# A change to a kernel

A Trainium2 kernel in raw Bass. Each change is traced through the code before it is run; then its result is given, and at the end why.

## The inputs

The reference program's inputs, by name, type and shape:

~~~text
x: float32 [1, 128, 256]
ctx_1024: float32 [1, 12544, 256]
mask_BxSxS2_bf0: bool [1, 128, 12544]
L0_xattn_Wq: float32 [256, 256]
L0_xattn_bq: float32 [256]
L0_xattn_Wk: float32 [256, 256]
L0_xattn_bk: float32 [256]
L0_xattn_Wv: float32 [256, 256]
L0_xattn_bv: float32 [256]
L0_attn_Wqvk: float32 [256, 768]
L0_attn_Wo: float32 [256, 256]
L0_ffn_w_gate: float32 [768, 256]
L0_ffn_w_up: float32 [768, 256]
L0_ffn_w_down: float32 [256, 768]
~~~

## The kernel

This version passes the check below. Parts that the changes do not touch are left out, as marked.

~~~python
import concourse.bass as bass
from concourse import mybir
from contextlib import ExitStack
H = 16
HD = 16
D = H * HD
Q = 128
SK = 12544
F = 768
P = 128
DC = D // P
KT = SK // P
T = 7
NB = KT // T
BK = T * P
HK = BK // 2
HT = H // DC
PR = H // 2
# ... lines 19 to 21 left out
VW = HD + 1
# ... lines 23 to 29 left out
GROUPS = [range(g + w * UP[0], g + UP[0] + w * UP[1]) for g in range(0, T * PR, sum(UP)) for w in range(2)]
UNITS = len(GROUPS)
SLOTS_P = 4
# ... lines 33 to 41 left out
FT = F // P
FH = F // 2
# ... lines 44 to 46 left out
WARM = (15, 13, 8, 10, 14, 18, 6, 2)
def perceiver_layer(nc: bass.Bass, x_d, ctx_d, maskn_d, maskt_d, wqn_d, wqr_d, bqn_d, bqr_d, wk_d, bk_d, wv_d, bv_d,
# ... lines 49 to 55 left out
    with ExitStack() as stack_of_contexts:
        enter = stack_of_contexts.enter_context
        def sb(name, shape, dt=f32):
            return enter(nc.sbuf_tensor(name, shape, dt))
        def sem(name):
            return enter(nc.semaphore(name))
# ... lines 62 to 79 left out
        wq_rest = middle[:, SK // 4:SK // 4 + DC * PR * P - FT * D]
        probs = [area[:, n * UP[0] * 2 * Q:(UP[0] + n * UP[1]) * 2 * Q] for area in (middle, late) for n in range(2)]
        v_in = sb("v_in", [P, 2 * T * H * VW])
# ... lines 83 to 86 left out
        down_w = sb("down_w", [P, FT * D])
# ... lines 88 to 91 left out
        wqvk = sb("wqvk", [P, DC, 3 * D])
        wo = sb("wo", [P, DC, D])
# ... lines 94 to 97 left out
        eye = sb("eye", [P, P])
        head_mask = sb("head_mask", [P, HT])
        row_mask = sb("row_mask", [P, 6])
        causal = sb("causal", [P, P])
        causal_b = sb("causal_b", [P, P], bf16)
        big_eye = sb("big_eye", [P, P], bf16)
        eye_b = sb("eye_b", [P, P], bf16)
        neg_max = sb("neg_max", [P, H], bf16)
        zeros_b = sb("zeros_b", [P, 512], bf16)
# ... lines 107 to 112 left out
        xn = sb("xn", [P, D])
        xt = sb("xt", [P, DC, Q])
        block_max = sb("block_max", [P, 2, H])
        row_max = sb("row_max", [P, H])
        peak = sb("peak", [P, 2])
# ... lines 118 to 124 left out
        ps_a = enter(nc.psum_tensor("ps_a", [P, 7, 512], f32))
        ps_k = enter(nc.psum_tensor("ps_k", [P, 512], f32))
        ps_v = ps_a[:, 6, :]
        UNIT_BANK = (0, UP[0] // 2)
        attended = ps_k[:, :]
        ps_x = ps_a[:, 4, :]
        turn_banks = (ps_v, ps_a[:, 5, :], ps_k[:, :], ps_a[:, 0, :])
        x_in, eye_in, wqn_in, bq_in, masks_in, rows_in = (
            sem(n) for n in ("x_in", "eye_in", "wqn_in", "bq_in", "masks_in", "rows_in"))
        wkv_in, bk_in, bv_in, mask_all_in, attn_w_in, ffn_w_in = (
            sem(n) for n in ("wkv_in", "bk_in", "bv_in", "mask_all_in", "attn_w_in", "ffn_w_in"))
        ctx_in = sem("ctx_in")
        mask_in = [sem(f"mask_in{i}") for i in range(2)]
        mask_t_in = [sem(f"mask_t_in{i}") for i in range(2)]
        hi_stored = [[sem(f"hi_stored{i}{m}") for m in range(DC)] for i in range(2)]
        lo_stored = [sem(f"lo_stored{m}") for m in range(DC)]
        v_stored = [sem(f"v_stored{i}") for i in range(2)]
        stack_in = [sem(f"stack_in{i}") for i in range(2)]
        v_back = [sem(f"v_back{i}") for i in range(2)]
        out_stored = sem("out_stored")
        consts_set, row_mask_clear, wq_spread = (sem(n) for n in ("consts_set", "row_mask_clear", "wq_spread"))
        ctx_hi_ready, ctx_split, w_split = sem("ctx_hi_ready"), sem("ctx_split"), sem("w_split")
        high_chunk, low_context = sem("high_chunk"), sem("low_context")
        max_copied, run_taken = sem("max_copied"), sem("run_taken")
        k_projected, v_projected, v_evacuated = (sem(n) for n in ("k_projected", "v_projected", "v_evacuated"))
# ... lines 150 to 161 stand in the diff
        self_scored, self_shifted, self_exp, probs_turned, self_attended = (
            sem(n) for n in ("self_scored", "self_shifted", "self_exp", "probs_turned", "self_attended"))
        even_copied, odd_copied = sem("even_copied"), sem("odd_copied")
        wv_ready, wv_turned, wv_copied, wo_done = sem("wv_ready"), sem("wv_turned"), sem("wv_copied"), sem("wo_done")
        peak_ready, peak_spread = sem("peak_ready"), sem("peak_spread")
        ffn_projected, gate_ready, sig_ready = sem("ffn_projected"), sem("gate_ready"), sem("sig_ready")
        up_scale_ready, up_shifted, up_clipped, up_unshifted, both_scales_ready, up_scaled = (
            sem(n) for n in ("up_scale_ready", "up_shifted", "up_clipped", "up_unshifted", "both_scales_ready", "up_scaled"))
        o_ready, o_turned, o0_copied, o1_copied, down_done, result_ready = (
            sem(n) for n in ("o_ready", "o_turned", "o0_copied", "o1_copied", "down_done", "result_ready"))
        dve_steps = sem("dve_steps")
        s_probs = middle[:, 0:H * Q].rearrange("p (h k) -> p h k", h=H)
        s_probs_t = middle[:, H * Q:2 * H * Q].rearrange("p (h q) -> p h q", h=H)
        w_blocks = w_raw.rearrange("p (n b) -> p n b", b=BLOCK)
        ffn_wt = w_raw[:, DC * F:].rearrange("p (w c o) -> p w c o", w=2, c=DC)
        down_wt = down_w[:, :].rearrange("p (t o) -> p t o", t=FT)
        q2_pad = late[:, 0:H * Q].rearrange("p (h q) -> p h q", h=H)
        k2_t = late[:, H * Q:H * Q + DC * Q].rearrange("p (m k) -> p m k", m=DC)
        v2_sb = late[:, 2304:2304 + H * VW].rearrange("p (h w) -> p h w", h=H)
        sums_sb = late[:, 2688:3200]
# ... lines 182 to 185 left out
        hidden = late[:, 3 * F:4 * F]
        hidden_t = middle[:, 0:F].rearrange("p (t q) -> p t q", t=FT)
        def wq_rows(c, first, end):
            at, end = (c * PR + first) * P, (c * PR + end) * P
            return down_w[:, at:end] if at < FT * D else wq_rest[:, at - FT * D:end - FT * D]
# ... lines 191 to 197 left out
        def _(sp):
# ... lines 199 to 202 left out
            sp.dma_start(eye[:], eye_d).then_inc(eye_in, 16)
# ... lines 204 to 208 left out
            sp.dma_start(mask_all.rearrange("p (b k) -> p b k", b=NB), maskn_d.rearrange("b p k -> p b k")).then_inc(mask_all_in, 16)
# ... lines 210 to 213 left out
            for slot in range(STRIDE):
                sp.dma_start(bqr[slot::STRIDE, :], bqr_d[0:2 * HD, :]).then_inc(rows_in, 16)
                if slot:
                    sp.dma_start(row_mask[slot::STRIDE, 0:2], pairmask_d[0:2 * HD, :]).then_inc(rows_in, 16)
            sp.dma_start(row_mask[SLOTS::STRIDE, 2:4], pairmask_d[0:2 * HD, :]).then_inc(rows_in, 16)
            sp.dma_start(bv[:], bv_d).then_inc(bv_in, 16)
            sp.dma_start(wqvk[:], wqvk_d).then_inc(attn_w_in, 16)
            sp.dma_start(wo[:], wo_d).then_inc(attn_w_in, 16)
# ... lines 222 to 232 left out
            with sp.Fori(1, NB // 2) as i:
# ... lines 234 to 237 left out
            def load_keys(b, par):
                for m in range(DC):
                    for slot in range(1, STRIDE):
                        src = (k_lo_d if slot == 2 else k_hi_d)[b, m]
                        sp.dma_start(k_stack[slot::STRIDE, par, m * PR // 2:(m + 1) * PR // 2, :].bitcast(f32),
                                     src.rearrange("(p r) k -> r p k", r=2 * HD)).then_inc(stack_in[par], 16)
            def load_values(b, par):
                sp.dma_start(v_in[:, par * T * H * VW:(par + 1) * T * H * VW], v_d[b]).then_inc(v_back[par], 16)
# ... lines 246 to 262 left out
            for m in range(DC):
                for par in range(2):
                    sp.wait_ge(hi_stored[par][m], 16 * NB // 2)
                sp.wait_ge(lo_stored[m], 16 * NB)
            for par in range(2):
                sp.wait_ge(v_stored[par], 16 * NB // 2)
            sp.wait_ge(lo_ready, NB * DC * 2)
            sp.wait_ge(row_max_ready, NB + 1)
# ... lines 271 to 273 left out
            with sp.Fori(1, NB // 2) as i:
                for par in range(2):
                    b = i * 2 + par
                    sp.wait_ge(scored, (b - 1) * UNITS)
                    load_keys(b, par)
                    sp.wait_ge(prob_slots_free, (b - 1) * UNITS + SLOTS_P)
# ... lines 280 to 282 left out
        def _(pool):
# ... lines 284 to 291 left out
            def split_context(s, par, first):
                pool.wait_ge(ctx_hi_ready, s + 1)
                for n in range(PIECES):
                    if not first:
                        pool.wait_ge(run_taken, (s - 2) * NA + VIA_ACT.index(PIECE_AFTER[n]) + 1)
                    c, half = n // 2, slice(n % 2 * HK, (n % 2 + 1) * HK)
                    nc.gpsimd.tensor_tensor(ctx_lo[:, par, c, half], ctx_t[:, c * BK:(c + 1) * BK][:, half],
                                            ctx_hi[:, par, c, half].bitcast(f32), ALU.subtract).then_inc(ctx_split, 1)
# ... lines 300 to 331 left out
            pool.wait_ge(v_projected, NB * NV)
            pool.wait_ge(ctx_split, NB * PIECES)
            nc.gpsimd.memset(k_stack[SR:SR + 1, 1, :, :].bitcast(f32), 1.0).then_inc(consts_set, 1)
            pool.wait_ge(max_scored, NB * H)
            for b in range(2):
                pool.wait_ge(mask_in[b], NB * 8)
                pool.dma_start(mask_b[:, b, :], maskt_d[b].bitcast(u8)).then_inc(mask_t_in[b], 16)
            with pool.Fori(1, NB // 2) as i:
                for par in range(2):
                    b = i * 2 + par
                    pool.wait_ge(mask_t_in[par], i * 16)
                    pool.wait_ge(scored, (b - 1) * UNITS)
                    pool.dma_start(mask_b[:, par, :], maskt_d[b].bitcast(u8)).then_inc(mask_t_in[par], 16)
        @block.scalar
        def _(act):
            def high_context(s, par):
                act.wait_ge(ctx_in, s * 16 + 16)
                nc.scalar.copy(ctx_hi[:, par].rearrange("p c k -> p (c k)"), ctx_t).then_inc(ctx_hi_ready, 1)
            act.wait_ge(ctx_in, 16)
            nc.scalar.copy(ctx_hi[:, 0, 0, :], ctx_t[:, 0:BK]).then_inc(high_chunk, 1)
            nc.scalar.copy(ctx_hi[:, 0, 1, :], ctx_t[:, BK:2 * BK]).then_inc(ctx_hi_ready, 1)
            act.wait_ge(wqn_in, 16)
            for rows, pairs in ((wq_rows(0, 0, PR), wqn[:, 0, :]), (wq_rows(1, 0, PR // 2), wqn[:, 1, 0:D // 2]),
                                (wq_rows(1, PR // 2, PR), wqn[:, 1, D // 2:])):
                nc.scalar.copy(rows.rearrange("p (n s) -> p n s", s=STRIDE),
                               pairs.unsqueeze(2).to_broadcast([P, pairs.shape[1], STRIDE])).then_inc(wq_spread, 1)
            act.wait_ge(bk_in, 16)
            act.wait_ge(consts_set, 5)
            def evacuate_keys(s, par, m, n, first):
# ... lines 361 to 363 left out
                nc.scalar.activation(k_hi[:, par, m, n * HK:(n + 1) * HK], ps_k[:, 0:HK], ACT.Identity,
                                     bias=bk[:, m:m + 1]).then_inc(hi_ready, 1)
            def evacuate_values(s, par, k):
                act.wait_ge(v_projected, s * NV + k + 1)
                tiles = V_TILES[k]
                nc.scalar.copy(v_new[:, par, tiles[0]:tiles[-1] + 1, :, 0:HD],
                               ps_v[:, 0:len(tiles) * D].rearrange("p (t h d) -> p t h d", t=len(tiles), h=H)
                               ).then_inc(v_evacuated, 1)
            def copy_scores(s, par, h):
                k = VIA_ACT.index(h)
                act.wait_ge(max_scored, s * H + h + 1)
                scores = ps_a[:, 2 * BUFFER[par][h]:2 * BUFFER[par][h] + 2, 0:HK]
                if isinstance(s, int) and s == 0:
                    nc.scalar.copy(running(h).rearrange("p (n k) -> p n k", n=2), scores).then_inc(run_taken, 1)
                else:
                    act.wait_ge(run_taken, s * NA + k - 1)
                    nc.scalar.copy(staged[:, (par * NA + k) % 2, :].rearrange("p (n k) -> p n k", n=2),
# ... lines 381 to 404 left out
            with act.Fori(1, NB // 2 - 1) as i:
                evacuate(i * 2, 0, False)
                evacuate(i * 2 + 1, 1, False)
            evacuate(NB - 2, 0, False)
            evacuate(NB - 1, 1, False, last=True)
            for h in range(LAG, H):
                if h in VIA_ACT:
                    copy_scores(NB - 1, 1, h)
            act.wait_ge(max_rows_ready, 1)
            act.wait_ge(q_spread, 8)
            nc.scalar.mul(q_stack[SR:SR + 1, 0:PR // 2, :, :].rearrange("p a b q -> p (a b q)"),
                          ps_a[SR:SR + 1, 0:2, :].rearrange("p a q -> p (a q)"), 1.0).then_inc(max_rows_set, 1)
            for par in range(2):
                act.wait_ge(v_stored[par], 16 * NB // 2)
            with act.Fori(0, NB // 2) as i:
                for u in range(2 * UNITS):
                    n = i * 2 * UNITS + u
                    act.wait_ge(scored, n + 1)
                    act.wait_ge(prob_slots_free, n + 1)
                    width = len(GROUPS[u % UNITS]) * 2 * Q
# ... lines 425 to 434 stand in the diff
                               turn_banks[g]).then_inc(odd_copied, 1)
            for g in range(4):
                act.wait_ge(self_shifted, g + 1)
                if g % 2 == 0:
                    for k in range(4):
                        h = 4 * g + k
                        last = nc.scalar.activation(s_probs[:, h, :], ps_a[:, g, k * Q:(k + 1) * Q], ACT.Exp,
                                                    bias=block_max[:, 1, h:h + 1], scale=1.0 / D ** 0.5)
                else:
                    last = nc.scalar.activation(s_probs[:, 4 * g:4 * g + 4, :], s_probs[:, 4 * g:4 * g + 4, :], ACT.Exp,
                                                scale=1.0 / D ** 0.5)
# ... lines 446 to 451 stand in the diff
            nc.scalar.activation(sig, gate_q, ACT.Sigmoid, scale=65536.0).then_inc(sig_ready, 1)
            act.wait_ge(up_scale_ready, 1)
            nc.scalar.activation(up_q.rearrange("p (n f) -> p n f", n=2), ps_a[:, 0:2, 0:FH], ACT.Identity,
                                 bias=magic[:, 0:1], scale=small[:, 13:14]).then_inc(up_shifted, 1)
            act.wait_ge(up_clipped, 1)
            nc.scalar.activation(up_q, up_q, ACT.Identity, bias=magic[:, 1:2]).then_inc(up_unshifted, 1)
            act.wait_ge(up_unshifted, 1)
            act.wait_ge(both_scales_ready, 1)
            nc.scalar.activation(up_q, up_q, ACT.Copy, scale=small[:, 14:15]).then_inc(up_scaled, 1)
            act.wait_ge(o_turned, 1)
            nc.scalar.activation(hidden_t[:, 0:3, :].rearrange("p t q -> p (t q)"), turn_banks[0][:, 0:3 * Q],
                                 ACT.Identity, bias=magic[:, 1:2]).then_inc(o0_copied, 1)
# ... lines 464 to 466 left out
        def _(dve):
# ... lines 468 to 472 left out
            def layernorm(src):
# ... lines 474 to 483 left out
                return nc.vector.tensor_scalar(xn[:], src, stats[:, 8:9], small[:, 5:6], ALU.subtract, ALU.mult)
            def copy_turned(nth, psum):
                dve.wait_ge(transposed, nth)
                nc.vector.tensor_copy(xt[:, :, :].rearrange("p c q -> p (c q)"), psum).then_inc(transposed_copied, 1)
            nc.vector.memset(row_mask[:], 0.0).then_inc(row_mask_clear, 1)
            dve.wait_ge(x_in, 16)
            layernorm(x0[:]).then_inc(normed, 1)
            dve.wait_ge(wkv_in, 32)
            link(nc.vector.tensor_copy(w_hi[:, :, :, :].rearrange("p w c n -> p (w c n)"), w_kv))
            copy_turned(1, ps_a[:, 0, 0:D])
# ... lines 494 to 501 left out
            def low_keys(s, par, m, n):
                half = slice(n * HK, (n + 1) * HK)
# ... lines 504 to 506 left out
                nc.vector.scalar_tensor_tensor(k_lo[:, m, half], ps_k[:, 0:HK], bk[:, m:m + 1],
                                               k_hi[:, par, m, half].bitcast(f32), ALU.add,
                                               ALU.subtract).then_inc(lo_ready, 1)
            dve.wait_ge(q_projected, 1)
            for m in range(DC):
                link(nc.vector.tensor_scalar(x3[:, m * Q:(m + 1) * Q], ps_a[:, 1, m * Q:(m + 1) * Q], bqn[:, m:m + 1],
                                             HD ** -0.5, ALU.add, ALU.mult))
            low_keys(0, 0, 0, 0)
            for m in range(DC):
                last = nc.vector.tensor_tensor(
                    q_pad[:, m * HT:(m + 1) * HT, :],
                    x3[:, m * Q:(m + 1) * Q].unsqueeze(1).to_broadcast([P, HT, Q]),
                    head_mask[:, :].unsqueeze(2).to_broadcast([P, HT, Q]), ALU.mult)
# ... lines 520 to 525 left out
            nc.vector.tensor_scalar(flag_i[0:1, 0:1], ps_a[0:1, 5, 0:1], 0.0, None, ALU.is_gt).then_inc(flag_ready, 1)
            dve.wait_ge(eye_in, 16)
            nc.vector.tensor_scalar(big_eye[:], eye[:], BIG, None, ALU.mult)
            nc.vector.tensor_copy(eye_b[:], eye[:])
            nc.vector.tensor_copy(causal_b[:], causal[:])
# ... lines 531 to 535 left out
            link(nc.vector.tensor_scalar(bqr[:], bqr[:], HD ** -0.5, None, ALU.mult))
            nc.vector.scalar_tensor_tensor(qr, ps_a[:, 2:4, :].rearrange("p a (b q) -> p (a b) q", q=Q), HD ** -0.5,
                                           bqr[:].unsqueeze(2).to_broadcast([P, PR, Q]), ALU.mult,
                                           ALU.add).then_inc(q_copied, 1)
            def maximum(s, par, h):
# ... lines 541 to 546 left out
                else:
                    taken = h - sum(a < h for a in VIA_ACT)
                    dve.wait_ge(max_scored, s * H + h + 1)
                    nc.vector.tensor_reduce(block_max[:, par, taken:taken + 1], ps_a[:, 2 * BUFFER[par][h]:2 * BUFFER[par][h] + 2, 0:HK],
# ... lines 551 to 566 left out
            with dve.Fori(1, NB // 2) as i:
                step(i * 2, 0)
                step(i * 2 + 1, 1)
            for h in range(LAG, H):
                maximum(NB - 1, 1, h)
            for tiles, at in ((run_early, ND), (run_middle, ND + 2), (run_late[:, :, :], ND + 6)):
# ... lines 573 to 577 left out
                link(nc.vector.tensor_reduce(row_max[:, at:at + tiles.shape[1]], tiles[:, :, 0:2 * width], AX.X, ALU.max))
# ... lines 579 to 581 left out
            nc.vector.tensor_scalar(q_stack[SR:SR + 1, PR // 2:PR, :, :].rearrange("p a b q -> p (a b q)"),
                                    ps_a[SR:SR + 1, 2:4, :].rearrange("p a q -> p (a q)"), 1.0, None,
                                    ALU.mult).then_inc(max_rows_set, 1)
            dve.wait_ge(ffn_w_in, 48)
            scale_b = w_scale[:, :].unsqueeze(2).to_broadcast([P, WN // BLOCK, BLOCK])
            rec_b = w_rec[:, :].unsqueeze(2).to_broadcast([P, WN // BLOCK, BLOCK])
            link(nc.vector.tensor_reduce(w_scale[:], w_blocks, AX.X, ALU.max, apply_absolute_value=True))
            link(nc.vector.tensor_scalar(w_scale[:], w_scale[:], 1.0 / 7.0, 1e-12, ALU.mult, ALU.max))
            link(nc.vector.reciprocal(w_rec[:], w_scale[:]))
            link(nc.vector.tensor_tensor(w_blocks, w_blocks, rec_b, ALU.mult))
            link(nc.vector.tensor_scalar(w_raw, w_raw, MAGIC, MAGIC, ALU.add, ALU.subtract))
            link(nc.vector.tensor_scalar(w_raw, w_raw, 7.0, -8.0, ALU.min, ALU.max))
            link(nc.vector.tensor_tensor(w_blocks, w_blocks, scale_b, ALU.mult))
            link(nc.vector.transpose(down_w[:], w_raw[:, 2 * DC * F:]))
            link(nc.vector.transpose(w_raw[:, 2 * DC * F:], w_raw[:, DC * F:2 * DC * F]))
# ... lines 597 to 604 stand in the diff
            link(nc.vector.tensor_tensor(xn[:, :].rearrange("p (h d) -> p h d", h=H), turned[:, :, 0:HD],
                                         stats[:, 0:H].unsqueeze(2).to_broadcast([P, H, HD]), ALU.mult))
            link(nc.vector.tensor_tensor(x1[:], x1[:], xn[:], ALU.add))
            layernorm(x1[:]).then_inc(normed, 1)
            copy_turned(2, ps_k[:, 0:D])
            nc.vector.memset(v2_sb[:, :, HD:VW], 1.0)
            for m in range(DC):
                dve.wait_ge(q2_projected, m + 1)
                nc.vector.tensor_tensor(
                    q2_pad[:, m * HT:(m + 1) * HT, :],
                    ps_a[:, 4 + m, 0:Q].unsqueeze(1).to_broadcast([P, HT, Q]),
                    head_mask[:, :].unsqueeze(2).to_broadcast([P, HT, Q]), ALU.mult).then_inc(q2_copied, 1)
            def copy_even(g):
                dve.wait_ge(probs_turned, g + 1)
                nc.vector.tensor_copy(s_probs_t[:, 4 * g:4 * g + 4, :].rearrange("p h q -> p (h q)"),
                                      turn_banks[g]).then_inc(even_copied, 1)
            for g in range(4):
                dve.wait_ge(self_scored, g + 1)
                scores = ps_a[:, g, :].rearrange("p (h k) -> p h k", h=4)
# ... lines 624 to 629 left out
                else:
                    nc.vector.tensor_tensor(s_probs[:, 4 * g:4 * g + 4, :], scores,
                                            block_max[:, 0, 4 * g:4 * g + 4].unsqueeze(2).to_broadcast([P, 4, Q]),
# ... lines 633 to 635 left out
            summed = ps_x[:, 0:H * VW].rearrange("p (h w) -> p h w", h=H)
            link(nc.vector.reciprocal(stats[:, 0:H], summed[:, :, HD]))
            nc.vector.tensor_tensor(xn[:, :].rearrange("p (h d) -> p h d", h=H), summed[:, :, 0:HD],
                                    stats[:, 0:H].unsqueeze(2).to_broadcast([P, H, HD]), ALU.mult).then_inc(wv_ready, 1)
            dve.wait_ge(wv_turned, 1)
            nc.vector.tensor_copy(xt[:, :, :].rearrange("p c q -> p (c q)"), ps_k[:, 0:D]).then_inc(wv_copied, 1)
            dve.wait_ge(wo_done, 1)
            link(nc.vector.tensor_tensor(x2[:], ps_x[:, 0:D], x1[:], ALU.add))
            def ask_peak(views):
                for n, view in enumerate(views):
                    last = nc.vector.tensor_reduce(peak[:, n:n + 1], view, AX.X, ALU.max, apply_absolute_value=True)
                last.then_inc(peak_ready, 1)
            def scales(nth, count, at):
                dve.wait_ge(peak_spread, nth)
                link(nc.vector.tensor_reduce(small[:, at:at + 1], ps_x[:, 0:count * P], AX.X, ALU.max))
                link(nc.vector.tensor_scalar(small[:, at:at + 1], small[:, at:at + 1], 1.0 / 32767.0, 1e-12,
                                             ALU.mult, ALU.max))
                return nc.vector.reciprocal(small[:, at + 1:at + 2], small[:, at:at + 1])
            def round_up_to_magic(dst, src, at):
                link(nc.vector.tensor_scalar(dst, src, small[:, at + 1:at + 2], MAGIC, ALU.mult, ALU.add))
                return nc.vector.tensor_scalar(dst, dst, MAGIC + 32767.0, MAGIC - 32768.0, ALU.min, ALU.max)
            link(layernorm(x2[:]))
            ask_peak([xn[:]])
            link(scales(1, 1, 8))
            round_up_to_magic(xn[:], xn[:], 8).then_inc(normed, 1)
            dve.wait_ge(transposed, 3)
            nc.vector.tensor_scalar(xt[:, :, :].rearrange("p c q -> p (c q)"), ps_k[:, 0:D], MAGIC, small[:, 8:9],
                                    ALU.subtract, ALU.mult).then_inc(transposed_copied, 1)
            up_ps, gate_ps = ps_a[:, 0:2, 0:FH], ps_a[:, 2:4, 0:FH]
            for n in range(2):
                dve.wait_ge(ffn_projected, n + 1)
                last = nc.vector.tensor_reduce(peak[:, n:n + 1], gate_ps[:, n, :], AX.X, ALU.max, apply_absolute_value=True)
            last.then_inc(peak_ready, 1)
            link(scales(2, 2, 8))
            link(nc.vector.tensor_scalar(small[:, 10:11], small[:, 8:9], 1.0 / 65536.0, None, ALU.mult))
            link(round_up_to_magic(gate_q.rearrange("p (n f) -> p n f", n=2), gate_ps, 8))
# ... lines 672 to 680 stand in the diff
            dve.wait_ge(up_shifted, 1)
            nc.vector.tensor_scalar(up_q, up_q, MAGIC + 32767.0, MAGIC - 32768.0, ALU.min, ALU.max).then_inc(up_clipped, 1)
            link(scales(4, 1, 8))
            nc.vector.tensor_scalar(small[:, 14:15], small[:, 8:9], small[:, 12:13], None, ALU.mult).then_inc(both_scales_ready, 1)
            link(round_up_to_magic(hidden, hidden, 8))
            dve.wait_ge(up_scaled, 1)
            link(nc.vector.scalar_tensor_tensor(hidden, hidden, MAGIC, up_q, ALU.subtract, ALU.mult))
            ask_peak([hidden])
            link(scales(5, 1, 8))
            for n in range(2):
                half = hidden[:, n * FH:(n + 1) * FH]
                round_up_to_magic(half, half, 8).then_inc(o_ready, 1)
            dve.wait_ge(o_turned, 2)
            nc.vector.tensor_scalar(hidden_t[:, 3:6, :].rearrange("p t q -> p (t q)"), turn_banks[1][:, 0:3 * Q],
                                    MAGIC, None, ALU.subtract).then_inc(o1_copied, 1)
            dve.wait_ge(down_done, 1)
            nc.vector.scalar_tensor_tensor(x3[:], ps_k[:, 0:D], small[:, 8:9], x2[:], ALU.mult, ALU.add).then_inc(result_ready, 1)
        @block.tensor
        def _(pe):
            part_pairs = ((w_hi, ctx_hi), (w_hi, ctx_lo), (w_lo, ctx_hi))
            terms = [(w, part, c) for w, part in part_pairs for c in range(DC)]
            def project_keys(s, par, m, n):
                if not (isinstance(s, int) and s == 0 and m == 0 and n == 0):
                    pe.wait_ge(lo_ready, (s * DC + m) * 2 + n)
                for k, (w, part, c) in enumerate(terms):
                    last = nc.tensor.matmul(ps_k[:, 0:HK], w[:, 0, c, m * P:(m + 1) * P],
                                            part[:, par, c, n * HK:(n + 1) * HK], start=(k == 0), stop=(k == len(terms) - 1))
                last.then_inc(k_projected, 1)
            def project_values(s, par, k):
                if not (isinstance(s, int) and s == 0 and k == 0):
                    pe.wait_ge(v_evacuated, s * NV + k)
                for n, t in enumerate(V_TILES[k]):
                    for j, (w, part, c) in enumerate(terms):
                        last = nc.tensor.matmul(ps_v[:, n * D:(n + 1) * D], part[:, par, c, t * P:(t + 1) * P],
# ... lines 715 to 724 left out
            def score_for_max(s, par, h, masked):
                m = h // HT
                if h % HT == 0:
# ... lines 728 to 742 left out
                for n in range(2):
                    out = ps_a[:, 2 * pair + n, 0:HK]
                    last = nc.tensor.matmul(out, q_pad[:, h, :], k_hi[:, par, m, n * HK:(n + 1) * HK],
                                            start=True, stop=not masked)
                    if masked:
                        last = nc.tensor.matmul(out, big_eye[:], mask_b[:, par, n * HK:(n + 1) * HK], start=False, stop=True)
                last.then_inc(max_scored, 1)
            def keep_clock(bank, count):
                for _ in range(count):
                    nc.tensor.matmul(bank, zeros_b[:, 0:P], zeros_b[:], start=True, stop=True)
            pe.wait_ge(consts_set, 1)
            keep_clock(ps_v, WARM_FIRST)
            pe.wait_ge(normed, 1)
            pe.wait_ge(eye_in, 16)
            for c in range(DC):
                last = nc.tensor.transpose(ps_a[:, 0, c * Q:(c + 1) * Q], xn[:, c * P:(c + 1) * P], eye[:])
# ... lines 759 to 761 left out
            for m in range(DC):
                for c in range(DC):
                    last = nc.tensor.matmul(ps_a[:, 1, m * Q:(m + 1) * Q], wqn[:, c, m * P:(m + 1) * P], xt[:, c, :],
# ... lines 765 to 772 left out
            for a in range(PR):
                for c in range(DC):
                    last = nc.tensor.matmul(ps_a[:, 2 + a // 4, (a % 4) * Q:(a % 4 + 1) * Q], wq_rows(c, a, a + 1), xt[:, c, :],
# ... lines 776 to 778 left out
            nc.tensor.matmul(ps_a[0:1, 5, 0:1], flag_f[:], ones_c[:], start=True, stop=True).then_inc(flag_summed, 1)
            pe.wait_ge(flag_ready, 1)
            masked_flag = pe.value_load(flag_i[0:1, 0:1], min_val=0, max_val=1)
            def attend(masked):
# ... lines 783 to 794 left out
                with pe.Fori(1, NB // 2) as i:
                    step(i * 2, 0)
                    step(i * 2 + 1, 1)
                for h in range(LAG, H):
                    score_for_max(NB - 1, 1, h, masked)
                pe.wait_ge(row_max_ready, NB + 1)
                columns = [h for h in range(H) if h not in VIA_ACT] + list(VIA_ACT)
                for h in range(H):
                    last = nc.tensor.matmul(ps_a[SR:SR + 1, h // 4, (h % 4) * Q:(h % 4 + 1) * Q], neg_max[:, columns.index(h):columns.index(h) + 1], eye_b[:],
                                            start=True, stop=True)
                    if h % HT == HT - 1:
                        last.then_inc(max_rows_ready, 1)
                pe.wait_ge(lo_ready, NB * DC * 2)
                nc.tensor.matmul(attended, zeros_b[:, 0:P], zeros_b[:], start=True, stop=True,
                                 skip_group_check=True).then_inc(prob_slots_free, SLOTS_P)
                pe.wait_ge(max_rows_set, 2)
                pe.wait_ge(v_evacuated, NB * NV)
                pe.wait_ge(q_spread, 8)
                pe.wait_ge(consts_set, 7)
                def score(b_par, u):
                    for k, g in enumerate(GROUPS[u]):
                        t, a = divmod(g, PR)
                        bank = UNIT_BANK[u % 2] + k // 2
                        last = nc.tensor.matmul(ps_a[:, bank, (k % 2) * 2 * Q:(k % 2 + 1) * 2 * Q],
                                                k_stack[:, b_par, a, t * P:(t + 1) * P],
                                                q_stack[:, a, :, :].rearrange("p b q -> p (b q)"),
                                                start=(k % 2 == 0), stop=(k % 2 == 1) and not masked, skip_group_check=True)
                        if masked and k % 2 == 1:
                            last = nc.tensor.matmul(ps_a[:, bank, :], big_eye[:],
                                                    mask_b[:, b_par, t * P:(t + 1) * P].unsqueeze(1).to_broadcast([P, 4, Q]),
                                                    start=False, stop=True, skip_group_check=True)
                    last.then_inc(scored, 1)
                def add_up(b_par, u, slot):
                    for k in range(2 * len(GROUPS[u])):
                        t, h = divmod(2 * GROUPS[u][0] + k, H)
                        j, c = h % 4, h // 4
                        last = nc.tensor.matmul(attended[32 * j:32 * j + VW, c * Q:(c + 1) * Q], v_ring[:, b_par, t, h, :],
                                                probs[slot][:, k * Q:(k + 1) * Q], start=False, stop=False,
                                                skip_group_check=True)
                    last.then_inc(prob_slots_free, 1)
                def arrive(b, par):
                    pe.wait_ge(stack_in[par], (b - par) * 48 + 96)
                    if masked:
# ... lines 838 to 846 stand in the diff
                                if nxt == UNITS:
                                    pe.wait_ge(consts_set, 8)
                                    arrive(i * 2 + 1, 1)
                                score(nxt // UNITS, nxt % UNITS)
# ... lines 851 to 856 stand in the diff
                score(0, 1)
# ... lines 858 to 967 stand in the diff
    import concourse.bacc as bacc
    from concourse.bass_utils import run_bass_kernel_spmd
    def chunks(w):
        return np.ascontiguousarray(np.asarray(w).reshape(-1, P, np.asarray(w).shape[1]).transpose(1, 0, 2))
    def squares(w):
        n_out, n_in = np.asarray(w).shape
        w = np.asarray(w).reshape(n_out // 32, 32, n_in // P, P // 32, 32)
        return w.transpose(3, 1, 2, 0, 4).reshape(P, n_in // P * n_out)
# ... lines 976 to 980 left out
    arrays = {
        "x": np.asarray(x)[0],
        "ctx": np.asarray(ctx_1024)[0].T.reshape(DC, P, NB, BK).transpose(2, 1, 0, 3),
        "maskn": words(mask.reshape(Q, NB, BK).transpose(1, 0, 2)),
        "maskt": words(mask.T.reshape(NB, T, P, Q).transpose(0, 2, 1, 3).reshape(NB, P, T * Q)),
        "wqn": wq_t,
        "wqr": np.broadcast_to(wq_t.reshape(P, DC, PR, 1, 2 * HD), (P, DC, PR, SLOTS, 2 * HD)).reshape(P, DC * PR * SR),
        "bqn": np.asarray(L0_xattn_bq).reshape(DC, P).T,
        "bqr": np.broadcast_to(np.asarray(L0_xattn_bq).reshape(1, PR, 2 * HD), (SLOTS, PR, 2 * HD)).transpose(0, 2, 1).reshape(SR, PR),
# ... lines 990 to 993 left out
        "wqvk": chunks(L0_attn_Wqvk),
        "wo": chunks(L0_attn_Wo),
# ... lines 996 to 998 left out
        "eye": np.eye(P, dtype=np.float32),
        "headmask": (rows[:, None] // HD == np.arange(HT)[None, :]).astype(np.float32),
        "pairmask": (rows[:SR, None] % 32 // HD == np.arange(2)[None, :]).astype(np.float32),
# ... lines 1002 to 1013 left out
~~~

## The check

Each version is built for the chip and then run in the instruction-level simulator with its race detector on. The run must end, and the outputs must be finite and agree with the reference within bounds. A version can fail by a data race, a semaphore race, a deadlock, NaN or inf, wrong values, a read of memory that it has not written, or a refusal by the build. The simulator fills memory that was never written with NaN and refuses most reads of bytes that still belong to an earlier tile.

## Change 1, to the kernel above

~~~diff
--- before.py
+++ after.py
@@ -150,12 +150,11 @@
         hi_ready, lo_ready = sem("hi_ready"), sem("lo_ready")
         max_scored, max_taken = sem("max_scored"), sem("max_taken")
         row_max_ready, max_rows_ready, max_rows_set = sem("row_max_ready"), sem("max_rows_ready"), sem("max_rows_set")
-        scored, exp_done, prob_slots_free, sums_done = (
-            sem(n) for n in ("scored", "exp_done", "prob_slots_free", "sums_done"))
+        scored, exp_done, prob_slots_free = (sem(n) for n in ("scored", "exp_done", "prob_slots_free"))
         q_ready, q_projected, q_copied, q_spread = sem("q_ready"), sem("q_projected"), sem("q_copied"), sem("q_spread")
         normed, transposed, transposed_copied = sem("normed"), sem("transposed"), sem("transposed_copied")
         flag_asked, flag_summed, flag_ready = sem("flag_asked"), sem("flag_summed"), sem("flag_ready")
-        sums_copied, sums_turned = sem("sums_copied"), sem("sums_turned")
+        left_sums_copied, right_sums_copied, sums_turned = sem("left_sums_copied"), sem("right_sums_copied"), sem("sums_turned")
         weights_ready = sem("weights_ready")
         q2_projected, k2_projected, v2_projected, q2_copied, k2_copied, v2_copied = (
             sem(n) for n in ("q2_projected", "k2_projected", "v2_projected", "q2_copied", "k2_copied", "v2_copied"))
@@ -425,10 +424,10 @@
                     nc.scalar.activation(probs[u % SLOTS_P][:, 0:width],
                                          ps_a[:, UNIT_BANK[u % 2]:UNIT_BANK[u % 2] + UP[u % 2] // 2, :].rearrange("p a n -> p (a n)"),
                                          ACT.Exp).then_inc(exp_done, 1)
+            act.wait_ge(prob_slots_free, NB * UNITS + SLOTS_P)
+            nc.scalar.copy(sums_sb[:, D:2 * D], attended[:, D:2 * D]).then_inc(right_sums_copied, 1)
             act.wait_ge(k2_projected, 1)
             nc.scalar.copy(k2_t.rearrange("p m k -> p (m k)"), ps_v[:, 0:D]).then_inc(k2_copied, 1)
-            act.wait_ge(v2_projected, 1)
-            nc.scalar.copy(v2_sb[:, :, 0:HD], ps_k[:, D:2 * D].rearrange("p (h d) -> p h d", h=H)).then_inc(v2_copied, 1)
             def copy_odd(g):
                 act.wait_ge(probs_turned, g + 1)
                 nc.scalar.copy(s_probs_t[:, 4 * g:4 * g + 4, :].rearrange("p h q -> p (h q)"),
@@ -446,6 +445,8 @@
                 last.then_inc(self_exp, 1)
                 if g == 2:
                     copy_odd(1)
+                    act.wait_ge(v2_projected, 1)
+                    nc.scalar.copy(v2_sb[:, :, 0:HD], ps_a[:, 1, 0:D].rearrange("p (h d) -> p h d", h=H)).then_inc(v2_copied, 1)
             copy_odd(3)
             nc.scalar.activation(stats[:, 23:24], magic[:, 0:1], ACT.Sigmoid)
             act.wait_ge(gate_ready, 1)
@@ -597,8 +598,8 @@
             nc.vector.transpose(w_raw[:, DC * F:2 * DC * F], w_raw[:, 0:DC * F]).then_inc(weights_ready, 1)
             dve.wait_ge(bv_in, 16)
             link(nc.vector.tensor_tensor(x1[:], x0[:], bv[:], ALU.add))
-            dve.wait_ge(sums_done, 1)
-            nc.vector.tensor_copy(sums_sb, attended).then_inc(sums_copied, 1)
+            dve.wait_ge(prob_slots_free, NB * UNITS + SLOTS_P)
+            nc.vector.tensor_copy(sums_sb[:, 0:D], attended[:, 0:D]).then_inc(left_sums_copied, 1)
             dve.wait_ge(sums_turned, 1)
             turned = ps_x.rearrange("p (h r) -> p h r", r=32)
             link(nc.vector.reciprocal(stats[:, 0:H], turned[:, :, HD]))
@@ -672,9 +673,9 @@
             nc.vector.tensor_scalar(gate_q, gate_q, MAGIC, small[:, 10:11], ALU.subtract, ALU.mult).then_inc(gate_ready, 1)
             dve.wait_ge(ffn_projected, 4)
             ask_peak([up_ps[:, n, :] for n in range(2)])
-            scales(3, 2, 12).then_inc(up_scale_ready, 1)
             dve.wait_ge(sig_ready, 1)
             link(nc.vector.tensor_scalar(sig, sig, 65536.0, MAGIC, ALU.mult, ALU.add))
+            scales(3, 2, 12).then_inc(up_scale_ready, 1)
             link(nc.vector.tensor_scalar(sig, sig, MAGIC + 65535.0, MAGIC, ALU.min, ALU.subtract))
             link(nc.vector.scalar_tensor_tensor(hidden, sig, 0.0, gate_q, ALU.max, ALU.mult))
             ask_peak([hidden])
@@ -838,9 +839,10 @@
                         pe.wait_ge(mask_t_in[par], (b - par) * 8 + 16)
                 def two_blocks(i, final):
                     for u in range(0, 2 * UNITS, 2):
+                        ending = final and u == 2 * UNITS - 2
                         for w in (u, u + 1):
-                            pe.wait_ge(exp_done, i * (2 * UNITS) + w + 1)
-                            if not (final and u == 2 * UNITS - 2):
+                            if not ending:
+                                pe.wait_ge(exp_done, i * (2 * UNITS) + w + 1)
                                 nxt = (w + 2) % (2 * UNITS)
                                 if nxt == 0:
                                     arrive(i * 2 + 2, 0)
@@ -851,6 +853,8 @@
                         if u % UNITS == 0:
                             pe.wait_ge(v_back[u // UNITS], i * 16 + 16)
                         for w in (u, u + 1):
+                            if ending:
+                                pe.wait_ge(exp_done, i * (2 * UNITS) + w + 1)
                             add_up(w // UNITS, w % UNITS, w % SLOTS_P)
                 arrive(0, 0)
                 score(0, 0)
@@ -858,110 +862,112 @@
                 with pe.Fori(0, NB // 2 - 1) as i:
                     two_blocks(i, False)
                 two_blocks(NB // 2 - 1, True)
+            def finish():
+                for c in range(4):
+                    pe.wait_ge(left_sums_copied if c < 2 else right_sums_copied, 1)
+                    last = nc.tensor.transpose(ps_x[:, c * P:(c + 1) * P], sums_sb[:, c * P:(c + 1) * P], eye[:])
+                last.then_inc(sums_turned, 1)
+                def turn_rows(nth):
+                    pe.wait_ge(normed, nth)
+                    for c in range(DC):
+                        last = nc.tensor.transpose(ps_k[:, c * Q:(c + 1) * Q], xn[:, c * P:(c + 1) * P], eye[:])
+                    last.then_inc(transposed, 1)
+                    pe.wait_ge(transposed_copied, nth)
+                keep_clock(ps_v, WARM[0])
+                turn_rows(2)
+                pe.wait_ge(attn_w_in, 32)
+                def project_rows(out, at):
+                    for c in range(DC):
+                        last = nc.tensor.matmul(out, wqvk[:, c, at:at + P], xt[:, c, :], start=(c == 0), stop=(c == DC - 1))
+                    return last
+                project_rows(ps_a[:, 4, 0:Q], 0).then_inc(q2_projected, 1)
+                project_rows(ps_v[:, 0:Q], 2 * D)
+                project_rows(ps_v[:, Q:2 * Q], 2 * D + P).then_inc(k2_projected, 1)
+                project_rows(ps_a[:, 5, 0:Q], P).then_inc(q2_projected, 1)
+                pe.wait_ge(k2_copied, 1)
+                for g in range(4):
+                    if g % 2 == 0:
+                        pe.wait_ge(q2_copied, g // 2 + 1)
+                    for k in range(4):
+                        h = 4 * g + k
+                        nc.tensor.matmul(ps_a[:, g, k * Q:(k + 1) * Q], q2_pad[:, h, :], k2_t[:, h // HT, :], start=(k == 0),
+                                         stop=False, skip_group_check=True)
+                    nc.tensor.matmul(ps_a[:, g, :], big_eye[:], causal_b[:, :].unsqueeze(1).to_broadcast([P, 4, Q]),
+                                     start=False, stop=True, skip_group_check=True).then_inc(self_scored, 1)
+                def turn_probs(g):
+                    pe.wait_ge(self_exp, g + 1)
+                    for k in range(4):
+                        last = nc.tensor.transpose(turn_banks[g][:, k * P:(k + 1) * P], s_probs[:, 4 * g + k, :], eye[:])
+                    last.then_inc(probs_turned, 1)
+                def attend_self(g):
+                    pe.wait_ge(odd_copied if g % 2 else even_copied, g // 2 + 1)
+                    for k in range(4):
+                        h = 4 * g + k
+                        last = nc.tensor.matmul(ps_x[:, h * VW:(h + 1) * VW], s_probs_t[:, h, :], v2_sb[:, h, :],
+                                                start=True, stop=True, skip_group_check=True)
+                    return last
+                turn_probs(0)
+                turn_probs(1)
+                for c in range(DC):
+                    last = nc.tensor.matmul(ps_a[:, 1, 0:D], xt[:, c, :], wqvk[:, c, D:2 * D], start=(c == 0), stop=(c == DC - 1))
+                last.then_inc(v2_projected, 1)
+                turn_probs(2)
+                pe.wait_ge(v2_copied, 1)
+                attend_self(0)
+                turn_probs(3)
+                attend_self(1)
+                attend_self(2)
+                attend_self(3).then_inc(self_attended, 1)
+                keep_clock(ps_v, WARM[7])
+                pe.wait_ge(wv_ready, 1)
+                for c in range(DC):
+                    last = nc.tensor.transpose(ps_k[:, c * Q:(c + 1) * Q], xn[:, c * P:(c + 1) * P], eye[:])
+                last.then_inc(wv_turned, 1)
+                pe.wait_ge(wv_copied, 1)
+                for c in range(DC):
+                    last = nc.tensor.matmul(ps_x[:, 0:D], xt[:, c, :], wo[:, c, :], start=(c == 0), stop=(c == DC - 1))
+                last.then_inc(wo_done, 1)
+                def spread_peaks(nth, count):
+                    pe.wait_ge(peak_ready, nth)
+                    for n in range(count):
+                        last = nc.tensor.matmul(ps_x[:, n * P:(n + 1) * P], peak[:, n:n + 1].to_broadcast([P, P]), eye[:],
+                                                start=True, stop=True)
+                    last.then_inc(peak_spread, 1)
+                keep_clock(ps_v, WARM[1])
+                spread_peaks(1, 1)
+                keep_clock(ps_v, WARM[2])
+                turn_rows(3)
+                pe.wait_ge(weights_ready, 1)
+                for w in (1, 0):
+                    for n in range(2):
+                        for c in range(DC):
+                            last = nc.tensor.matmul(ps_a[:, 2 * w + n, 0:FH], xt[:, c, :], ffn_wt[:, w, c, n * FH:(n + 1) * FH],
+                                                    start=(c == 0), stop=(c == DC - 1))
+                            if (w, n, c) == (0, 0, 0):
+                                spread_peaks(2, 2)
+                        last.then_inc(ffn_projected, 1)
+                keep_clock(ps_v, WARM[3])
+                spread_peaks(3, 2)
+                keep_clock(ps_v, WARM[4])
+                spread_peaks(4, 1)
+                keep_clock(ps_v, WARM[5])
+                spread_peaks(5, 1)
+                keep_clock(ps_v, WARM[6])
+                for t in range(FT):
+                    if t % 3 == 0:
+                        pe.wait_ge(o_ready, t // 3 + 1)
+                    last = nc.tensor.transpose(turn_banks[t // 3][:, (t % 3) * Q:(t % 3 + 1) * Q], hidden[:, t * P:(t + 1) * P], eye[:])
+                    if t % 3 == 2:
+                        last.then_inc(o_turned, 1)
+                for t in range(FT):
+                    if t % 3 == 0:
+                        pe.wait_ge(o1_copied if t else o0_copied, 1)
+                    last = nc.tensor.matmul(ps_k[:, 0:D], hidden_t[:, t, :], down_wt[:, t, :], start=(t == 0), stop=(t == FT - 1))
+                last.then_inc(down_done, 1)
             for masked in (False, True):
                 with pe.If(masked_flag == int(masked)):
                     attend(masked)
-            nc.tensor.matmul(ps_v[0:1, 0:1], zeros_b[:, 0:1], zeros_b[:, 0:1], start=True, stop=True).then_inc(sums_done, 1)
-            pe.wait_ge(sums_copied, 1)
-            for c in range(4):
-                last = nc.tensor.transpose(ps_x[:, c * P:(c + 1) * P], sums_sb[:, c * P:(c + 1) * P], eye[:])
-            last.then_inc(sums_turned, 1)
-            def turn_rows(nth):
-                pe.wait_ge(normed, nth)
-                for c in range(DC):
-                    last = nc.tensor.transpose(ps_k[:, c * Q:(c + 1) * Q], xn[:, c * P:(c + 1) * P], eye[:])
-                last.then_inc(transposed, 1)
-                pe.wait_ge(transposed_copied, nth)
-            keep_clock(ps_v, WARM[0])
-            turn_rows(2)
-            pe.wait_ge(attn_w_in, 32)
-            def project_rows(out, at):
-                for c in range(DC):
-                    last = nc.tensor.matmul(out, wqvk[:, c, at:at + P], xt[:, c, :], start=(c == 0), stop=(c == DC - 1))
-                return last
-            project_rows(ps_a[:, 4, 0:Q], 0).then_inc(q2_projected, 1)
-            project_rows(ps_v[:, 0:Q], 2 * D)
-            project_rows(ps_v[:, Q:2 * Q], 2 * D + P).then_inc(k2_projected, 1)
-            project_rows(ps_a[:, 5, 0:Q], P).then_inc(q2_projected, 1)
-            for c in range(DC):
-                last = nc.tensor.matmul(ps_k[:, D:2 * D], xt[:, c, :], wqvk[:, c, D:2 * D], start=(c == 0), stop=(c == DC - 1))
-            last.then_inc(v2_projected, 1)
-            pe.wait_ge(k2_copied, 1)
-            for g in range(4):
-                if g % 2 == 0:
-                    pe.wait_ge(q2_copied, g // 2 + 1)
-                for k in range(4):
-                    h = 4 * g + k
-                    nc.tensor.matmul(ps_a[:, g, k * Q:(k + 1) * Q], q2_pad[:, h, :], k2_t[:, h // HT, :], start=(k == 0),
-                                     stop=False, skip_group_check=True)
-                nc.tensor.matmul(ps_a[:, g, :], big_eye[:], causal_b[:, :].unsqueeze(1).to_broadcast([P, 4, Q]),
-                                 start=False, stop=True, skip_group_check=True).then_inc(self_scored, 1)
-            pe.wait_ge(v2_copied, 1)
-            def turn_probs(g):
-                pe.wait_ge(self_exp, g + 1)
-                for k in range(4):
-                    last = nc.tensor.transpose(turn_banks[g][:, k * P:(k + 1) * P], s_probs[:, 4 * g + k, :], eye[:])
-                last.then_inc(probs_turned, 1)
-            def attend_self(g):
-                pe.wait_ge(odd_copied if g % 2 else even_copied, g // 2 + 1)
-                for k in range(4):
-                    h = 4 * g + k
-                    last = nc.tensor.matmul(ps_x[:, h * VW:(h + 1) * VW], s_probs_t[:, h, :], v2_sb[:, h, :],
-                                            start=True, stop=True, skip_group_check=True)
-                return last
-            for g in range(3):
-                turn_probs(g)
-            attend_self(0)
-            attend_self(1)
-            turn_probs(3)
-            attend_self(2)
-            attend_self(3).then_inc(self_attended, 1)
-            keep_clock(ps_v, WARM[7])
-            pe.wait_ge(wv_ready, 1)
-            for c in range(DC):
-                last = nc.tensor.transpose(ps_k[:, c * Q:(c + 1) * Q], xn[:, c * P:(c + 1) * P], eye[:])
-            last.then_inc(wv_turned, 1)
-            pe.wait_ge(wv_copied, 1)
-            for c in range(DC):
-                last = nc.tensor.matmul(ps_x[:, 0:D], xt[:, c, :], wo[:, c, :], start=(c == 0), stop=(c == DC - 1))
-            last.then_inc(wo_done, 1)
-            def spread_peaks(nth, count):
-                pe.wait_ge(peak_ready, nth)
-                for n in range(count):
-                    last = nc.tensor.matmul(ps_x[:, n * P:(n + 1) * P], peak[:, n:n + 1].to_broadcast([P, P]), eye[:],
-                                            start=True, stop=True)
-                last.then_inc(peak_spread, 1)
-            keep_clock(ps_v, WARM[1])
-            spread_peaks(1, 1)
-            keep_clock(ps_v, WARM[2])
-            turn_rows(3)
-            pe.wait_ge(weights_ready, 1)
-            for w in (1, 0):
-                for n in range(2):
-                    for c in range(DC):
-                        last = nc.tensor.matmul(ps_a[:, 2 * w + n, 0:FH], xt[:, c, :], ffn_wt[:, w, c, n * FH:(n + 1) * FH],
-                                                start=(c == 0), stop=(c == DC - 1))
-                        if (w, n, c) == (0, 0, 0):
-                            spread_peaks(2, 2)
-                    last.then_inc(ffn_projected, 1)
-            keep_clock(ps_v, WARM[3])
-            spread_peaks(3, 2)
-            keep_clock(ps_v, WARM[4])
-            spread_peaks(4, 1)
-            keep_clock(ps_v, WARM[5])
-            spread_peaks(5, 1)
-            keep_clock(ps_v, WARM[6])
-            for t in range(FT):
-                if t % 3 == 0:
-                    pe.wait_ge(o_ready, t // 3 + 1)
-                last = nc.tensor.transpose(turn_banks[t // 3][:, (t % 3) * Q:(t % 3 + 1) * Q], hidden[:, t * P:(t + 1) * P], eye[:])
-                if t % 3 == 2:
-                    last.then_inc(o_turned, 1)
-            for t in range(FT):
-                if t % 3 == 0:
-                    pe.wait_ge(o1_copied if t else o0_copied, 1)
-                last = nc.tensor.matmul(ps_k[:, 0:D], hidden_t[:, t, :], down_wt[:, t, :], start=(t == 0), stop=(t == FT - 1))
-            last.then_inc(down_done, 1)
+                    finish()
 def kernel(x, ctx_1024, mask_BxSxS2_bf0, L0_xattn_Wq, L0_xattn_bq, L0_xattn_Wk, L0_xattn_bk, L0_xattn_Wv, L0_xattn_bv,
            L0_attn_Wqvk, L0_attn_Wo, L0_ffn_w_gate, L0_ffn_w_up, L0_ffn_w_down):
     import numpy as np
~~~

### Trace

1. The hunks, in order.
   - Semaphores: `sums_done` and `sums_copied` go; `left_sums_copied` and `right_sums_copied` come.
   - ACT after the exp loop: waits `prob_slots_free`, copies `attended[:, D:2*D]` into `sums_sb[:, D:2*D]`; the v2 copy leaves this place.
   - ACT at `g == 2`: the v2 copy returns, reading `ps_a[:, 1, 0:D]`.
   - DVE: waits `prob_slots_free`, copies `attended[:, 0:D]`.
   - DVE: `scales(3, 2, 12)` moves behind the first `sig` operation.
   - PE `two_blocks`: `ending` delays the `exp_done` waits of the final pair.
   - PE tail: becomes `finish()`, called inside each `pe.If`; the per-column waits, v2 projection, `v2_copied` wait and `turn_probs(3)` move.

2. Does the count `NB * UNITS + SLOTS_P` get reached, and only at the end? NB = 98 / 7 = 14. The zeroing matmul adds SLOTS_P = 4. `add_up` adds one per w, 2 * UNITS per call of `two_blocks`, and the calls number 6 + 1 = 7, so the sum is 14 * UNITS. Total: 14 * UNITS + 4, the waited value. Only PE increments, and the increment sits on the last matmul of the unit. The Trainium skill's TensorE page states that MATMULs complete in program order, so that value covers every accumulation. The removed `sums_done` matmul carried nothing else.

3. Could the ending score or add up early? On the first trip w = 0 still waits exp_done >= 1, then scores unit 2. On a middle trip i = 3, w = 0 waits 6 * UNITS + 1. On the last trip u = 2 * UNITS - 2 scores nothing; each `add_up` waits `i * 2 * UNITS + w + 1` just before reading its slot. The final one waits 14 * UNITS, so ACT has also finished every read of the scored banks. That protects `ps_x` (bank 4) and `ps_v` (bank 6) when `finish` writes them.

4. Is `sums_sb` = late 2688:3200 still in use as a probs slot? Probs slots 2 and 3 live in `late`. Both copies wait for the last `add_up`, which itself waited for the last exp. Reads and writes of the slots are therefore over. The DVE half is late 2688:2944 and the ACT half 2944:3200, disjoint. Transposes 0 and 1 wait for the left half, 2 and 3 for the right. All four column blocks have a writer.

5. May the two copies read PSUM together? `attended = ps_k[:, :]`, [128, 512] fp32, is one 2 KiB bank. DVE: `dve.wait_ge(prob_slots_free, NB * UNITS + SLOTS_P)` then a read of columns 0:256. ACT: the identical wait, then a read of columns 256:512. Both cover all four quadrants.
   Is there an order by another path? DVE's earlier waits are `ffn_w_in` and `bv_in`, with the weight work before them; if that work ends during the long attention loop, DVE stands at the wait too. ACT has just left its exp loop. `left_sums_copied` is awaited only by PE, as is `right_sums_copied`. No edge joins the two reads. Both can start on the same increment, each with 256 elements per partition.
   The PSUM page of the Trainium skill states that ScalarE read with VectorE read on one bank and quadrant collides, even at disjoint columns. The old code had a single DVE read here.

6. Do later PE writes of `ps_k` meet these reads? `turn_rows(2)` writes it after the c = 2 wait on the right half and `normed` 2. Ordered against both.

7. Bank 1 for v2: are its scores still needed? The projection follows `turn_probs(1)`, which waits self_exp >= 2. Group 1 was shifted by DVE from bank 1 into `s_probs` before ACT exponentiated it in SBUF. The v2 write is thus after the bank's last score read. ACT's read waits `v2_projected`; the next writer of bank 1 is the FFN projection, behind `v2_copied`.

8. Is there a cycle at v2? PE: turn 0, turn 1, v2, turn 2, wait v2_copied. ACT: exp 0 to 2, increments self_exp to 3, `copy_odd(1)` needs probs_turned 2, then v2_projected. Each requirement lies earlier on PE. ACT then does exp 3, and PE's `turn_probs(3)` needs self_exp 4, with only `attend_self(0)` before it. That needs even_copied 1, whose DVE placement is left out; group 0 has been turned by then. `turn_banks[3]` is bank 0, whose scores were read before self_exp 1. `turn_banks[2]` is `ps_k`, last read before transposed_copied 2. No cycle shows.

9. Does `attend_self` read v2's ones column, in late 2304:2576, before its memset? DVE memsets it before the q2 copies; PE has waited `q2_copied` 2 and `v2_copied` 1. ACT fills only 0:HD. Both parts have a writer.

10. Does the moved `scales(3, 2, 12)` block? ACT increments `sig_ready` before it waits `up_scale_ready`, so DVE's `sig_ready` wait clears. peak_spread 3 needs peak_ready 3, issued by the `ask_peak` above. Then small[:, 12:14] is written and the next `ask_peak([hidden])` follows the spread, so `peak` is not overwritten under PE. `small[:, 12:13]` is read after `up_shifted`, itself behind `up_scale_ready`.

11. `finish()` in both If bodies: one body runs for masked_flag 0 or 1, so each increment happens once. `flag_i` fixed the register earlier. Semaphore count is unchanged, two out and two in.

12. Weighing. Counts, waits and bank reuse close in steps 2 to 4 and 6 to 11. What stays open is step 5: an ACT read and a DVE read of bank `ps_k` released by the same semaphore value, with no edge between them. The data itself would be the same in a model that ignores banks, so the doubt is whether the check reports a read beside a read. By the rule for the chip it is a PSUM bank conflict, and it is expected first, at the end of cross-attention.

Verdict before the run: it fails with a data race (chance of passing: 45 in 100).

### Result

The version failed with a data race.

~~~text
PsumBankConflict: PSUM bank conflict (core 0): Activation READ(ps_k) and the earlier DVE READ(ps_k) both use PSUM bank 7, partitions 0-31, and nothing orders them: the earlier instruction is DVE instruction #344 and engine Activation is only synchronized with DVE instructions through #332.
Prior Instruction I-1420 : DVE TensorCopy wait:S[prob_slots_free]>=116 out=[dt.float32@early_set+7296:[[9184, 128], [1, 256]]] in=[dt.float32@ps_k_set:[[512, 128], [1, 256]]]  update:S[left_sums_copied]++1
Current Instruction I-977 : ACT TensorCopy wait:S[prob_slots_free]>=116 out=[dt.float32@early_set+7552:[[9184, 128], [1, 256]]] in=[dt.float32@ps_k_set+256:[[512, 128], [1, 256]]]  update:S[right_sums_copied]++1
~~~

## Trying a fix

Step 5 found it: DVE #344 (I-1420) and Activation I-977 read `ps_k`, bank 7, both on `prob_slots_free` >= 116; Activation knows DVE only through #332. A repair orders the reads. Left first suits PE, which turns columns 0 and 1 first.

~~~diff
--- before.py
+++ after.py
@@ -426,4 +426,5 @@
                                          ACT.Exp).then_inc(exp_done, 1)
             act.wait_ge(prob_slots_free, NB * UNITS + SLOTS_P)
+            act.wait_ge(left_sums_copied, 1)
             nc.scalar.copy(sums_sb[:, D:2 * D], attended[:, D:2 * D]).then_inc(right_sums_copied, 1)
             act.wait_ge(k2_projected, 1)
~~~

The increment sits on the DVE copy, so the Activation read starts after that read of `ps_k` has ended. DVE needs nothing from the waiting ACT code to reach its copy, so no cycle arises, and `left_sums_copied` is counted once. The remaining risk is a second fault that this stop hid, in the moved v2 copy, the `finish` bodies or the left-out `copy_even` calls; the printed waits there close, so a pass is likely. Chance of passing: 88 in 100.

The patched version passed the check.

The run confirms that one edge from the DVE copy to the ACT copy ends the conflict, in the simulator only, as the patched version was not run on a chip. The patch cures the fault and keeps both half copies on their engines. It gives up the overlap of the two reads of `ps_k`. The run does not prove the other hunks one by one, and the calls of `copy_even` remain left out.

## Why change 1 failed

The rule goes by bank and 32-partition quadrant, not by columns, and reads against reads are included; the Trainium skill's PSUM page gives it. Before the change a single DVE `tensor_copy(sums_sb, attended)` evacuated the bank, so no second engine read it at that point.

On a chip. The reads do harm if they overlap in time: the skill page reports `PSUM_COLLISION` for ScalarE read with VectorE read, status 1004, mostly with wrong data. This kernel was not run on a chip.

The trace in hindsight. The forecast was right, and step 5 decided it. One detail of step 5 is misplaced: the printed weight work stands after the wait on `ffn_w_in` and before the wait on `bv_in`, not before both; this adds no order between the two reads. The result settles the doubt of step 12, whether the check reports a read beside a read; it does. Steps 7 and 8 rested partly on left-out lines, the DVE branches of the self-attention loop and the place of `copy_even`. The patched version keeps the v2 move, the `ending` waits, the moved `scales(3, 2, 12)` and `finish()`, and it passed, which fits steps 2, 3 and 7 to 11 in the simulator. The count of step 2, 14 * UNITS + 4, agrees with 116 for UNITS = 8.

To carry over. When two different engines among TensorE, ACT and DVE access one PSUM bank in the same quadrant, as in an evacuation split between ACT and DVE, check that waits order one access after the end of the other, directly or by way of other instructions; disjoint columns, a shared starting wait and both accesses being reads do not keep them apart.
